# A change to a kernel

A Trainium2 kernel in Tile. Each change is traced through the code before it is run; then its result is given, and at the end why.

## The inputs

From the reference program:

~~~python
kernel_name = 'mk_cond_seq_d2_seqx_r4_4bc551'
~~~

The reference program's inputs, by name, type and shape:

~~~text
x: float32 [2, 1024, 288]
cond_1152: float32 [2, 288]
L0_cond_W_qkv: float32 [288, 864]
L0_cond_b_qkv: float32 [864]
L0_cond_W_proj: float32 [288, 288]
L0_cond_b_proj: float32 [288]
L0_cond_W_fc1: float32 [288, 1152]
L0_cond_b_fc1: float32 [1152]
L0_cond_W_fc2: float32 [1152, 288]
L0_cond_b_fc2: float32 [288]
L0_cond_W_ada: float32 [288, 1728]
L0_cond_b_ada: float32 [1728]
L1_cond_qkv_w: float32 [288, 864]
L1_cond_qkv_b: float32 [864]
L1_cond_proj_w: float32 [288, 288]
L1_cond_proj_b: float32 [288]
L1_cond_fc1_w: float32 [288, 1152]
L1_cond_fc1_b: float32 [1152]
L1_cond_fc2_w: float32 [1152, 288]
L1_cond_fc2_b: float32 [288]
L1_cond_ada_w: float32 [288, 1728]
L1_cond_ada_b: float32 [1728]
~~~

## The kernel

This version passes the check below. Parts that the changes do not touch are left out, as marked.

~~~python
from contextlib import ExitStack
import concourse.bass as bass
import concourse.tile as tile
from concourse import mybir
from concourse.masks import make_identity
from concourse._compat import with_exitstack
F32 = mybir.dt.float32
F32R = mybir.dt.float32r
BF16 = mybir.dt.bfloat16
I32 = mybir.dt.int32
AF = mybir.ActivationFunctionType
ALU = mybir.AluOpType
AX = mybir.AxisListType
B, T, C = 2, 1024, 288
H, D = 16, 18
FF = 1152
NT = T // 128
NF = FF // 128
EPS = 1e-6
SCALE = float(D) ** -0.5
SLOT = 2688
NSLOT = 8
VW = 320
PASSES = [
# ... lines 25 to 35 left out
    def __init__(self, g):
        self.g, self.done, self.value = g, False, None
    def step(self):
        if not self.done:
            try:
                next(self.g)
            except StopIteration as e:
                self.done, self.value = True, e.value
@with_exitstack
def tile_dit2(ctx: ExitStack, tc: tile.TileContext, x, cond, *rest):
# ... lines 46 to 48 left out
    W = [dict(zip(names, rest[10 * l : 10 * l + 10])) for l in range(2)]
    const = ctx.enter_context(tc.tile_pool(name="const", bufs=1))
    slots = ctx.enter_context(tc.tile_pool(name="slots", bufs=NSLOT))
    work = ctx.enter_context(tc.tile_pool(name="work", bufs=2))
    psum = ctx.enter_context(tc.tile_pool(name="psum", bufs=2, space=bass.MemoryType.PSUM))
    dram = ctx.enter_context(tc.tile_pool(name="dram", bufs=1, space=bass.MemoryType.DRAM))
    def slot(shape, dt, name):
        return slots.tile(shape, dt, tag="slot", name=name)
    def ps_s(name):
        return psum.tile([128, 1024], F32, tag="S", name=name)
    def ps_t(name):
        return psum.tile([128, 512], F32, tag="T", name=name)
    def ps_m(name):
        return psum.tile([128, 512], F32, tag="M", name=name)
    def stg(shape, dt, name):
        return work.tile(shape, dt, tag="stg", name=name, bufs=4)
    def t288(name):
        return work.tile([128, C], F32, tag="t288", name=name, bufs=3)
    def dma(out, in_):
        if out.dtype == F32R:
            out = out.bitcast(F32)
        if in_.dtype == F32R:
            in_ = in_.bitcast(F32)
        nc.sync.dma_start(out=out, in_=in_)
    ident = const.tile([128, 128], F32, name="ident")
    make_identity(nc, ident)
    pbuf = const.tile([128, 2, 4, 512], F32, name="pbuf")
    qbuf = const.tile([128, 4, T], F32R, name="qbuf")
    kbuf = const.tile([128, 4, 2, T], F32R, name="kbuf")
# ... lines 78 to 85 left out
    od = [dram.tile([T, C], F32, name=f"od{b}") for b in range(B)]
    xs = [dram.tile([T, C], F32, name=f"xs{b}") for b in range(B)]
    csil = const.tile([97, 3, B], F32, name="csil")
    adad = [dram.tile([B, 6, C], F32, name=f"adad{l}") for l in range(2)]
    def prep_cond():
        c6 = work.tile([6, 96], F32, name="c6")
        dma(out=c6, in_=cond.rearrange("b (k p) -> (b k) p", p=96))
        pc = ps_m("pc")
        nc.tensor.transpose(pc[:96, :6], c6, ident[:6, :6])
        ce = work.tile([96, 6], F32, name="ce")
        nc.scalar.activation(ce, pc[:96, :6], AF.Exp, scale=-1.0)
        cd = work.tile([96, 6], F32, name="cd")
        nc.vector.tensor_scalar(cd, ce, 1.0, None, ALU.add)
        cr = work.tile([96, 6], F32, name="cr")
        nc.vector.reciprocal(cr, cd)
        nc.vector.memset(csil, 1.0)
        nc.vector.tensor_tensor(
            csil[:96].rearrange("p k b -> p b k"),
            cr.rearrange("p (b k) -> p b k", b=B),
            pc[:96, :6].rearrange("p (b k) -> p b k", b=B),
            ALU.mult,
        )
    def ada_rows(l, c0, n):
        wa = slot([97, 3, n * C], F32, f"wa{l}{c0}")
        cols = slice(c0 * C, (c0 + n) * C)
        dma(out=wa[:96], in_=W[l]["W_ada"][:, cols].rearrange("(k p) n -> p k n", p=96))
        dma(out=wa[96:97, 2, :], in_=W[l]["b_ada"][cols].unsqueeze(0))
        row = slot([B, n, C], F32, f"adarow{l}{c0}")
        for i in range(n):
            comp = c0 + i
            pa = ps_m(f"pa{l}{comp}")
            for k in range(3):
                kr = 97 if k == 2 else 96
                nc.tensor.matmul(
                    pa[:B, :C],
                    csil[:kr, k, :],
                    wa[:kr, k, i * C : (i + 1) * C],
                    start=(k == 0),
                    stop=(k == 2),
                )
            nc.vector.tensor_scalar(
                row[:, i, :], pa[:B, :C], 1.0 if comp % 3 == 1 else 0.0, None, ALU.add
            )
        dma(out=adad[l][:, c0 : c0 + n, :], in_=row)
    def ada_load(l, c0, n, b):
        ad = work.tile([128, n, C], F32, tag=f"ada{c0}", name=f"ada{l}{c0}{b}")
        dma(
            out=ad.rearrange("p c n -> p (c n)"),
            in_=adad[l][b, c0 : c0 + n, :].rearrange("c n -> (c n)").partition_broadcast(128),
        )
        return ad
    def copy(eng, out, in_):
        if eng == "a":
            nc.scalar.copy(out, in_)
        elif eng == "v":
            nc.vector.tensor_copy(out, in_)
        else:
            nc.gpsimd.tensor_copy(out, in_)
    def sub(eng, out, a, b):
        (nc.vector if eng == "v" else nc.gpsimd).tensor_tensor(out, a, b, ALU.subtract)
    def load_stack(w, c0, n, name, eng="gg", raw=None, wt=None):
        if raw is None:
            raw = slot([128, 5, n], F32, name + "r")
        for dst, r0, k, s0 in (
            (0, 0, 128, 0),
            (1, 0, 128, 128),
            (2, 0, 32, 256),
            (2, 32, 96, 0),
            (3, 0, 128, 96),
# ... lines 155 to 165 left out
    def load_fc2(w, name, eng="gg"):
        raw = slot([128, NF, C], F32, name + "r")
        dma(out=raw, in_=w.rearrange("(k p) n -> p k n", p=128))
        wh = slot([128, NF, C], F32R, name + "h")
        wl = slot([128, NF, C], F32R, name + "l")
        copy(eng[0], wh, raw)
        sub(eng[1], wl, raw, wh.bitcast(F32))
        return wh, wl
    def bcast_bias(v, c0, name):
        t = work.tile([128, C], F32, tag="bias", name=name, bufs=2)
        dma(out=t, in_=v[c0 : c0 + C].partition_broadcast(128))
        return t
    def ln_stats(xt, mv, name):
        st = work.tile([128, 6], F32, tag="st", name="st" + name)
        nc.vector.bn_stats(st, xt)
        nc.vector.bn_aggr(mv, st)
    def ln_rstd(mv, n, name):
        v = work.tile([128, n], F32, tag=f"v{n}", name="v" + name)
        nc.vector.tensor_scalar(v, mv[:, :, 1], EPS, None, ALU.add)
        y = work.tile([128, n], F32, tag=f"y{n}", name="y" + name)
        nc.vector.tensor_scalar(y.bitcast(I32), v.bitcast(I32), 1, None, ALU.arith_shift_right)
        nc.vector.tensor_scalar(
            y.bitcast(I32), y.bitcast(I32), -1, 0x5F3759DF, ALU.mult, ALU.add
        )
        nc.vector.tensor_scalar(v, v, -0.5, None, ALU.mult)
        for i in range(3):
            a = work.tile([128, n], F32, tag=f"a{n}", name=f"a{i}" + name)
            nc.vector.tensor_tensor(a, y, y, ALU.mult)
            nc.vector.tensor_tensor(a, a, v, ALU.mult)
            nc.vector.scalar_tensor_tensor(y, a, 1.5, y, ALU.add, ALU.mult)
        return y
    def ln_apply(xt, mean, rs, sc1, sh, name):
        t = t288("lt" + name)
        nc.vector.scalar_tensor_tensor(t, xt, mean, sc1, ALU.subtract, ALU.mult)
        h = t288("lh" + name)
        nc.vector.scalar_tensor_tensor(h, t, rs, sh, ALU.mult, ALU.add)
        return h
    def split(src, name):
        sp = work.tile([128, 640], F32R, tag="sp", name="sp" + name, bufs=4)
        spf = sp.bitcast(F32)
        nc.scalar.copy(sp[:, 0:C], src)
        nc.vector.tensor_tensor(sp[:, C : 2 * C], src, spf[:, 0:C], ALU.subtract)
        nc.gpsimd.tensor_copy(sp[:, 576:640], spf[:, 224:288])
        return spf
    def transpose(spf, dst, name, ev):
        pt = ps_s("pt" + name)
        for i in range(5):
            nc.tensor.transpose(pt[:, 128 * i : 128 * (i + 1)], spf[:, 128 * i : 128 * (i + 1)], ident)
        pv = pt[:, 0:640].rearrange("p (k t) -> p k t", t=128)
        if len(dst.shape) == 4:
            pv = pv.rearrange("p k (i r) -> p k i r", r=16)
        copy(ev, dst, pv)
    def split_transpose(src, dst, name, ev):
        transpose(split(src, name), dst, name, ev)
    def phase_q(l, b, L):
        src = x[b] if l == 0 else xs[b]
        hT = [slot([128, 5, 512], F32R, f"hT{l}{b}{i}") for i in range(2)]
        V = slot([128, NT, VW], F32, f"V{l}{b}")
        nc.gpsimd.memset(V, 1.0)
        L.V[b] = V
        qks = dram.tile([32, 2, D, T], F32R, name=f"qks{l}{b}")
        L.qks[b] = qks
        for i in range(NT):
            nm = f"q{l}{b}{i}"
            if i % 4 == 0:
                mv = work.tile([128, 4, 2], F32, tag="mv4", name=f"mv{l}{b}{i}")
                xq = []
                for j in range(4):
                    xt = work.tile([128, C], F32, tag="xt", name=f"xt{nm}{j}", bufs=4)
                    dma(out=xt, in_=src[(i + j) * 128 : (i + j + 1) * 128, :])
                    ln_stats(xt, mv[:, j, :], f"{nm}{j}")
                    xq.append(xt)
                rs = ln_rstd(mv, 4, nm)
            j = i % 4
            h = ln_apply(
                xq[j], mv[:, j, 0:1], rs[:, j : j + 1], L.msa[b][:, 1, :], L.msa[b][:, 0, :], nm
            )
            split_transpose(h, hT[i // 4][:, :, (i % 4) * 128 : (i % 4) * 128 + 128], nm, "va"[i % 2])
            yield
        for half in range(2):
            for mt in (0, 2, 1, 3, 4):
                m0 = mt * 126
                mm = min(126, 2 * C - m0)
                wt, wo = (L.wqk0, m0) if mt < 3 else (L.wqk1, m0 - 378)
                pq = ps_m(f"pq{l}{b}{half}{mt}")
                for n, (xa, wa, kr) in enumerate(PASSES):
                    nc.tensor.matmul(
                        pq[:mm, :],
                        wt[:kr, wa, wo : wo + mm],
# ... lines 255 to 287 left out
    LEAD = 11
    def phase_a(l, L):
        nblk = B * 8
        pairs = {}
        mx = {}
        acc = {}
        P = {}
        def load_pair(b, p):
            qt, kt = qbuf[:, p % 4], kbuf[:, p % 4]
            qks = L.qks[b]
            h = 2 * p
            dma(out=qt[0:72, :], in_=qks[h : h + 2].rearrange("h a d t -> (h a d) t"))
            dma(out=qt[72:108, :], in_=qks[h : h + 2, 0])
            for e in range(2):
                ks = qks[16 + h + e]
                r, r2 = 36 * e, 72 + 18 * e
                dma(out=kt[r : r + 18, e, :], in_=ks[0])
                dma(out=kt[r + 18 : r + 36, e, :], in_=ks[0])
                dma(out=kt[r2 : r2 + 18, e, :], in_=ks[1])
            pairs[(b, p)] = (qt, kt)
        def blk(n):
            return n // 8, (n % 8) // 2, n % 2
        later = []
        def s_tile(s, e):
            n, i = divmod(s, 8)
            b, g, half = blk(n)
            if i == 0 and e == 0:
                mx[n] = work.tile([128, 16], F32, tag="mx", name=f"mx{l}{n}", bufs=3)
            qt, pp = divmod(i, 2)
            qst, kt = pairs[(b, 2 * g + pp)]
            tl = ps_s(f"S{l}{s}{e}")
            q0 = half * 512 + qt * 128
            for c in range(2):
                nc.tensor.matmul(
                    tl[:, 512 * c : 512 * c + 512],
                    qst[0:108, q0 : q0 + 128],
                    kt[0:108, e, 512 * c : 512 * c + 512],
                    start=True,
                    stop=True,
                )
            col = 4 * (2 * pp + e) + qt
            nc.vector.tensor_reduce(mx[n][:, col : col + 1], tl, AX.X, ALU.max)
            if i == 7 and e == 1:
                later.append(lambda: max_rows(n))
        def max_rows(n):
            b, g, half = blk(n)
            pm = ps_m(f"pm{l}{n}")
            nc.tensor.transpose(pm[:16, :128], mx[n], ident)
            mr = work.tile([16, 128], F32R, tag="mr", name=f"mr{l}{n}")
            nc.vector.tensor_scalar(mr, pm[:16, :128], -1.0, None, ALU.mult)
            for i in range(2):
                dma(
                    out=pairs[(b, 2 * g + i)][0][108:110, half * 512 : half * 512 + 512],
                    in_=mr[8 * i : 8 * i + 8, :],
                )
        def st_pair(s, pp):
            n, kt_i = divmod(s, 8)
            b, g, half = blk(n)
            p = P[s] = pbuf[:, s % 2]
            qst, kt = pairs[(b, 2 * g + pp)]
            for e in range(2):
                tl = ps_t(f"T{l}{s}{pp}{e}")
                nc.tensor.matmul(
                    tl,
                    kt[0:110, e, kt_i * 128 : kt_i * 128 + 128],
                    qst[0:110, half * 512 : half * 512 + 512],
                    start=True,
                    stop=True,
                )
                nc.scalar.activation(p[:, 2 * pp + e, :], tl, AF.Exp, scale=SCALE)
        def av_step(s):
            n, kt_i = divmod(s, 8)
            b, g, half = blk(n)
            if kt_i == 0:
                acc[n] = ps_m(f"av{l}{n}")
            p = P.pop(s)
            for j in range(4):
                h = 4 * g + j
                nc.tensor.matmul(
                    acc[n][32 * j : 32 * j + 32, :],
                    L.V[b][:, kt_i, 19 * h : 19 * h + 32],
                    p[:, j, :],
                    start=(kt_i == 0),
                    stop=(kt_i == 7),
                )
            if kt_i == 7:
                ot = stg([128, 512], F32, f"ot{l}{n}")
                nc.scalar.copy(ot, acc.pop(n))
                later.append(lambda: finish(n, ot))
        def finish(n, ot):
# ... lines 378 to 384 left out
            rd = work.tile([128, 4, 4], F32, tag="rd", name=f"rd{l}{n}")
            nc.vector.reciprocal(rd, pv[:, :, :, D])
            on = work.tile([128, C], F32, tag="ox", name=f"on{l}{n}")
# ... lines 388 to 400 left out
        nsteps = nblk * 8
        for t in range(-LEAD, nsteps + 1):
            s = t + LEAD
            if t == -LEAD:
                for p in range(4):
                    load_pair(0, p)
            elif s % 16 == 12 and s > 16:
                q = 2 * (s // 16) + 2
                if q < 16:
                    for i in range(2):
                        load_pair((q + i) // 8, (q + i) % 8)
            todo, later = later, []
            if 0 <= t < nsteps:
                st_pair(t, 0)
            for f in todo:
                f()
            if s < nsteps:
                s_tile(s, 0)
                s_tile(s, 1)
            if 0 <= t < nsteps:
                st_pair(t, 1)
            if 0 < t:
                av_step(t - 1)
            yield t
        for f in later:
            f()
    def gate_bias(l, b, L):
        g1 = work.tile([128, C], F32, tag="gb1", name=f"gb1{l}{b}", bufs=1)
        nc.gpsimd.tensor_tensor(g1, L.gate[b][:, 0, :], L.bp, ALU.mult)
        g2 = work.tile([128, C], F32, tag="gb2", name=f"gb2{l}{b}", bufs=1)
        nc.gpsimd.tensor_tensor(g2, L.mlp[b][:, 2, :], L.b2, ALU.mult)
        L.gb[b] = (g1, g2)
    def mlp_front(l, b, L, q, rows, osrc):
        if q == 0:
            gate_bias(l, b, L)
        h2 = qflat[:, 1280 * (q % 2) : 1280 * (q % 2) + 1280].rearrange("p (k t) -> p k t", k=5)
        mv = work.tile([128, 2, 2], F32, tag="mv2", name=f"mv2{l}{b}{q}")
        x2, xin, so, sh = [], [], [], []
        nms = [f"p{l}{b}{q}{i}" for i in range(2)]
        for i, nm in enumerate(nms):
            xt = work.tile([128, C], F32, tag="xt", name="xt" + nm, bufs=4)
            dma(out=xt, in_=rows[i])
            nc.gpsimd.tensor_tensor(xt, xt, L.gb[b][0], ALU.add)
            xin.append(xt)
            x2.append(work.tile([128, C], F32, tag="x2", name="x2" + nm, bufs=4))
            so.append(split(osrc(i), "o" + nm))
        yield
        oT = []
        for i, nm in enumerate(nms):
            oT.append(work.tile([128, 5, 128], F32R, tag="oT", name="oT" + nm))
            transpose(so[i], oT[i], "o" + nm, "v")
            yield
        for i, nm in enumerate(nms):
            pp = ps_m("pp" + nm)
            for n, (xa, wa, kr) in enumerate(PASSES):
                nc.tensor.matmul(
                    pp[:, :C], oT[i][:kr, xa, :], L.wp[:kr, wa, :], start=(n == 0), stop=(n == 6)
                )
            t = t288("pt" + nm)
            nc.vector.tensor_tensor(t, pp[:, :C], L.gate[b][:, 0, :], ALU.mult)
            nc.vector.tensor_tensor(x2[i], t, xin[i], ALU.add)
            ln_stats(x2[i], mv[:, i, :], nm)
            if i == 0:
                yield
        rs = ln_rstd(mv, 2, f"p{l}{b}{q}")
        for i, nm in enumerate(nms):
            h = ln_apply(
                x2[i], mv[:, i, 0:1], rs[:, i : i + 1], L.mlp[b][:, 1, :], L.mlp[b][:, 0, :], nm
            )
            sh.append(split(h, "h" + nm))
            nc.gpsimd.tensor_tensor(x2[i], x2[i], L.gb[b][1], ALU.add)
        yield
        for i, nm in enumerate(nms):
            transpose(sh[i], h2[:, :, i * 128 : i * 128 + 128], "h" + nm, "a")
            if i == 0:
                yield
        return h2, x2
    def mlp_back(l, b, L, q, h2, x2, dst):
        gelu = AF.Gelu_apprx_tanh if l == 0 else AF.Gelu
        gh = slot([128, NF, 256], F32R, f"gh{l}{b}{q}")
        gl = slot([128, NF, 256], F32R, f"gl{l}{b}{q}")
        for m in range(NF):
            pf = ps_t(f"pf{l}{b}{q}{m}")
            wt = L.w1[m // 3]
            mo = (m % 3) * 128
            for n, (xa, wa, kr) in enumerate(PASSES):
                nc.tensor.matmul(
                    pf[:, :256],
                    wt[:kr, wa, mo : mo + 128],
                    h2[:kr, xa, :],
                    start=(n == 0),
                    stop=(n == 6),
                )
            g = stg([128, 256], F32, f"g{l}{b}{q}{m}")
            bias = L.b1[:, m : m + 1]
            nc.scalar.activation(g, pf[:, :256], gelu, bias=bias)
            nc.scalar.activation(gh[:, m, :], pf[:, :256], gelu, bias=bias)
            nc.vector.tensor_tensor(gl[:, m, :], g, gh[:, m, :].bitcast(F32), ALU.subtract)
            yield
        pz = ps_s(f"pz{l}{b}{q}")
        terms = [(k, g, w) for k in range(NF) for g, w in ((gh, L.w2h), (gh, L.w2l), (gl, L.w2h))]
        for i in range(2):
            po = pz[:, 512 * i : 512 * i + C]
            for n, (k, g, w) in enumerate(terms):
                nc.tensor.matmul(
                    po, g[:, k, i * 128 : i * 128 + 128], w[:, k, :], start=(n == 0), stop=(n == 26)
                )
                if n % 9 == 8 and n < 26:
                    yield
            t = t288(f"zt{l}{b}{q}{i}")
            nc.vector.tensor_tensor(t, po, L.mlp[b][:, 2, :], ALU.mult)
            y = t288(f"y{l}{b}{q}{i}")
            nc.vector.tensor_tensor(y, t, x2[i], ALU.add)
            dma(out=dst[i], in_=y)
            if i == 0:
                yield
    def rows0(t, b, q):
        return [t[b][(2 * q + i) * 128 : (2 * q + i + 1) * 128, :] for i in range(2)]
    def front0(b, q, L):
        def osrc(i):
            ox = work.tile([128, C], F32, tag="ox", name=f"ox{b}{q}{i}")
            dma(out=ox, in_=rows0(od, b, q)[i])
            return ox
        return mlp_front(0, b, L, q, rows0(x, b, q), osrc)
    QPARTS = (0, 1, 0, 1, 0, 2)
    KPARTS = (0, 0, 1, 1, 2, 0)
    def make_masks():
        mq = slot([8, 16 * 256], BF16, "mq")
        m1 = slot([8, 8, 32], F32, "m1")
        nc.vector.tensor_copy(m1, ident[:8, :8].unsqueeze(2).to_broadcast([8, 8, 32]))
        nc.vector.tensor_copy(
            mq.rearrange("p (h n) -> p h n", h=16),
            m1.rearrange("p i r -> p (i r)").unsqueeze(1).to_broadcast([8, 16, 256]),
        )
        mk = slot([10, 16 * 256], BF16, "mk")
        nc.vector.memset(mk, 1.0)
        nc.vector.tensor_scalar(mk[:8], mq, -1.0, 1e30, ALU.add, ALU.mult)
        md = [dram.tile([n, 16 * 256], BF16, name=f"md{n}") for n in (8, 10)]
        dma(out=md[0], in_=mq)
        dma(out=md[1], in_=mk)
        return md
    def phase_q1(b, qtr, L):
        hT = qflat[:, 2560:3840].rearrange("p (k t) -> p k t", k=5)
        sp = []
        for i in range(2):
            nm = f"r{b}{qtr}{i}"
            xt = work.tile([128, C], F32, tag="xt", name="xt" + nm, bufs=4)
            t0 = qtr * 256 + i * 128
            dma(out=xt, in_=xs[b][t0 : t0 + 128, :])
            mv = work.tile([128, 1, 2], F32, tag="mv1", name="mv" + nm)
            ln_stats(xt, mv[:, 0, :], nm)
            rs = ln_rstd(mv, 1, nm)
            h = ln_apply(xt, mv[:, 0, 0:1], rs, L.msa[b][:, 1, :], L.msa[b][:, 0, :], nm)
            sp.append(split(h, nm))
        yield
        for i in range(2):
            dst = hT.rearrange("p k (i o r) -> p o k i r", i=8, o=2)[:, i]
            transpose(sp[i], dst, f"r{b}{qtr}{i}", "va"[i])
        yield
        qkd = dram.tile([32, 3, D, 256], BF16, name=f"qkd{b}{qtr}")
        vd = L.vd[b]
        L.qkd[b, qtr] = qkd
        for mt in range(7):
            mm = min(126, 3 * C - mt * 126)
            wt, wo = L.wqkv[mt // 2], (mt % 2) * 126
            pq = ps_m(f"pq{b}{qtr}{mt}")
            for n, (xa, wa, kr) in enumerate(PASSES):
                nc.tensor.matmul(
                    pq[:mm, :256],
                    wt[:kr, wa, wo : wo + mm],
                    hT[:kr, xa, :],
                    start=(n == 0),
                    stop=(n == 6),
                )
            nm = f"{b}{qtr}{mt}"
            bq = L.bqkv[:mm, mt : mt + 1]
            full = stg([128, 256], F32, "f" + nm)
            nc.scalar.activation(full[:mm], pq[:mm, :256], AF.Identity, bias=bq)
            u0, nu = mt * 7, mm // D
            nqk = max(0, min(nu, 32 - u0))
            if nqk < nu:
                v0 = nqk * D
                dma(out=vd[u0 + nqk - 32 : u0 + nu - 32, :, 256 * qtr : 256 * qtr + 256], in_=full[v0:mm])
            if nqk:
                mq = nqk * D
                bb = stg([128, 3, 256], BF16, "b" + nm)
                nc.scalar.activation(bb[:mq, 0, :], pq[:mq, :256], AF.Identity, bias=bq[:mq])
                r1 = stg([128, 256], F32, "r1" + nm)
                nc.vector.tensor_tensor(r1[:mq], full[:mq], bb[:mq, 0, :], ALU.subtract)
                nc.scalar.copy(bb[:mq, 1, :], r1[:mq])
                nc.gpsimd.tensor_tensor(bb[:mq, 2, :], r1[:mq], bb[:mq, 1, :], ALU.subtract)
                for k in range(3):
                    dma(out=qkd[u0 : u0 + nqk, k], in_=bb[:mq, k, :])
            yield
    kturn = [0]
    def kview(dt):
        i = kturn[0] % 2
        kturn[0] += 1
        t = kbuf[:, 2 * i : 2 * i + 2].rearrange("p a e t -> p (a e t)")
        return t.bitcast(dt)
    def phase_v1(b, L):
        vt = kview(F32).rearrange("p (h n) -> p h n", h=16)
# ... lines 603 to 609 left out
        L.V = pbuf.rearrange("p o b c -> p o (b c)").rearrange("p o (r c d) -> p o r c d", r=16, c=4)
        for r in range(0, 32, 4):
# ... lines 612 to 617 left out
            else:
                nc.vector.tensor_copy(dst, pv)
            yield
    def phase_a1(b, qtr, L, md):
        qkd = L.qkd[b, qtr]
        nm = f"{b}{qtr}"
        kv = kview(BF16).rearrange("p (w h n) -> p w h n", w=2, h=16)
        st = []
        for w, parts in enumerate((QPARTS, KPARTS)):
            t = kv[:, w]
            for k, part in enumerate(parts):
                dma(
                    out=t[18 * k : 18 * k + 18],
                    in_=qkd[16 * w : 16 * w + 16, part].rearrange("h d n -> d h n"),
                )
            dma(out=t[108 : 116 + 2 * w].rearrange("p h n -> p (h n)"), in_=md[w])
            st.append(t.rearrange("p h (i r) -> p (h i) r", r=32))
        qs, ks = st
        yield
        mrow = []
        for o in range(2):
            on = f"{nm}{o}"
            mx = work.tile([128, 16], F32, tag="mx1", name="mx" + on)
            for half in range(2):
                ps = ps_s(f"s{half}" + on)
                for i in range(8):
                    r = 16 * o + 8 * half + i
                    nc.tensor.matmul(
                        ps[:, 128 * i : 128 * i + 128],
                        qs[0:116, :, r],
                        ks[0:116, :, r],
                        start=True,
                        stop=True,
                    )
                nc.vector.tensor_reduce(
                    mx[:, 8 * half : 8 * half + 8], ps.rearrange("p (g n) -> p g n", n=128), AX.X, ALU.max
                )
                if half:
                    mh = work.tile([128, 2, 16], BF16, tag="mh", name="mh" + on)
                    nc.vector.tensor_scalar(mh[:, 0, :], mx, -1.0, None, ALU.mult)
                    nc.vector.scalar_tensor_tensor(
                        mh[:, 1, :], mx, -1.0, mh[:, 0, :], ALU.mult, ALU.subtract
                    )
                    for k in range(2):
                        dma(out=qs[116 + k : 117 + k, :, 16 * o : 16 * o + 16], in_=mh[:, k, :])
                yield
        av = [None, None]
        P = {}
        res = []
        def av_step(o, m):
            if m == 0:
                av[o] = ps_m(f"av{nm}{o}")
            for j in range(4):
                nc.tensor.matmul(
                    av[o][32 * j : 32 * j + 32, 128 * m : 128 * m + 128],
                    L.V[:, o, 4 * m + j, qtr, :],
                    P[o, m][:, 128 * j : 128 * j + 128],
                    start=True,
                    stop=True,
                )
            if m == 3:
                ot = stg([128, 512], F32, f"ot{nm}{o}")
                nc.scalar.copy(ot, av[o])
                av[o] = ot
        def finish(o):
# ... lines 683 to 689 left out
            rd = work.tile([128, 16], F32, tag="rd1", name="rd" + on)
            nc.vector.reciprocal(rd, pj[:, :, D])
            ox = work.tile([128, C], F32, tag="ox", name="ox" + on)
# ... lines 693 to 721 left out
        return res
    def rows1(t, b, qtr):
        v = t[b].rearrange("(h r) c -> h r c", r=64)
        return [v[:, 8 * g : 8 * g + 8, :] for g in (2 * qtr, 2 * qtr + 1)]
    def load_q_weights(l, L):
        w = W[l]
        L.wqk0 = load_stack(w["W_qkv"], 0, 378, f"wqk0{l}", "av")
        L.wqk1 = load_stack(w["W_qkv"], 378, 198, f"wqk1{l}", "av")
        L.wv = load_stack(w["W_qkv"], 576, 288, f"wv{l}", "ag")
        L.bqk = work.tile([128, 5], F32, tag="bqk", name=f"bqk{l}", bufs=1)
        dma(
            out=L.bqk[:126, 0:4], in_=w["b_qkv"][0:504].rearrange("(m p) -> p m", p=126)
        )
        dma(out=L.bqk[:72, 4:5], in_=w["b_qkv"][504:576].unsqueeze(1))
        L.bv = bcast_bias(w["b_qkv"], 2 * C, "bv")
    def load_q_weights1(L):
        w = W[1]
        L.wqkv = []
        for i in range(4):
            n = min(252, 864 - 252 * i)
            raw = pflat[:, 1280 * (i % 3) : 1280 * (i % 3) + 5 * n].rearrange("p (k n) -> p k n", k=5)
            wt = kbuf[:, i].rearrange("p e t -> p (e t)")[:, : 7 * n].rearrange("p (k n) -> p k n", k=7)
            L.wqkv.append(load_stack(w["W_qkv"], 252 * i, n, f"wqkv{i}", "ag", raw, wt))
        L.bqkv = work.tile([128, 7], F32, tag="bqkv", name="bqkv", bufs=1)
        dma(out=L.bqkv[:126, 0:6], in_=w["b_qkv"][0:756].rearrange("(m p) -> p m", p=126))
        dma(out=L.bqkv[:108, 6:7], in_=w["b_qkv"][756:864].unsqueeze(1))
    def load_p_weights(l, L, eng):
        w = W[l]
        L.wp = load_stack(w["W_proj"], 0, C, f"wp{l}", eng)
        L.bp = bcast_bias(w["b_proj"], 0, "bp")
        yield
        L.w1 = []
        for i in range(3):
            L.w1.append(load_stack(w["W_fc1"], 384 * i, 384, f"w1{l}{i}", eng))
            yield
        L.w2h, L.w2l = load_fc2(w["W_fc2"], f"w2{l}", eng)
        L.b1 = work.tile([128, NF], F32, tag="b1", name=f"b1{l}", bufs=1)
        dma(out=L.b1, in_=w["b_fc1"].rearrange("(m p) -> p m", p=128))
        L.b2 = bcast_bias(w["b_fc2"], 0, "b2")
    def drain(g):
        while True:
            try:
                next(g)
            except StopIteration as e:
                return e.value
    def weave(*gens):
        gens = [(g if isinstance(g, Gen) else Gen(g), n) for g, n in gens]
        while not all(g.done for g, _ in gens):
            for g, n in gens:
                for _ in range(n):
                    g.step()
        return [g.value for g, _ in gens]
    prep_cond()
    L = L0 = Block()
    L.V, L.qks, L.gb = [None] * B, [None] * B, [None] * B
    ada_rows(0, 0, 3)
    load_q_weights(0, L)
    L.msa = [ada_load(0, 0, 2, b) for b in range(B)]
    drain(phase_q(0, 0, L))
    ada_rows(0, 3, 3)
    L.gate = [ada_load(0, 2, 1, b) for b in range(B)]
    L.mlp = [ada_load(0, 3, 3, b) for b in range(B)]
    A = phase_a(0, L)
    PE, ACT = mybir.EngineType.PE, mybir.EngineType.Activation
    order = tc.manual_schedule(engines={PE})
    order.__enter__()
    Q = phase_q(0, 1, L)
# ... lines 789 to 793 left out
    pw = load_p_weights(0, L, "gg")
    P0 = [(b, q) for b in range(B) for q in range(4)]
    fr = Gen(front0(0, 0, L))
    for t in A:
        if t in (66, 74, 82, 98, 106):
            next(pw, None)
        if t == 10:
            ada_rows(1, 0, 3)
            ada_rows(1, 3, 3)
        if t == 12:
            md = make_masks()
        if t >= 120:
            fr.step()
    order.__exit__(None, None, None)
    order = tc.manual_schedule(engines={PE, ACT})
    order.__enter__()
    def run(pattern, **gens):
        for c in pattern.replace(" ", ""):
            if gens[c] is not None:
                gens[c].step()
        for c, g in gens.items():
            while c != "A" and g is not None and not g.done:
                g.step()
    L = L1 = Block()
    L.gb = [None] * B
    L.qkd = {}
    L.vd = [dram.tile([16, D, T], F32, name=f"vd{b}") for b in range(B)]
    load_q_weights1(L1)
    run("", F=fr)
    for i, (b, q) in enumerate(P0):
        bk = Gen(mlp_back(0, b, L0, q, *fr.value, rows0(xs, b, q)))
        fr = Gen(front0(*P0[i + 1], L0)) if i < 7 else None
        if i == 2:
            L1.msa = [ada_load(1, 0, 2, b) for b in range(B)]
        qn = Gen(phase_q1(*P0[i - 2], L1)) if i >= 2 else None
        run("FBBFFQBBFBFBBQBBQ QBFQBQFBQBQBQB", B=bk, F=fr, Q=qn)
    pw = Gen(load_p_weights(1, L, "ag"))
    for i in (6, 7):
        run("QQWQQWQQWQQWQ", Q=Gen(phase_q1(*P0[i], L)), W=pw)
    L.gate = [ada_load(1, 2, 1, b) for b in range(B)]
    L.mlp = [ada_load(1, 3, 3, b) for b in range(B)]
    def attn(i):
        def g():
            b, q = P0[i]
            if q == 0:
                yield from phase_v1(b, L)
            return (yield from phase_a1(b, q, L, md))
        return Gen(g())
    def front1(i, ox):
        b, q = P0[i]
        return Gen(mlp_front(1, b, L, q, rows1(xs, b, q), lambda k: ox[k]))
    an = [attn(i) for i in range(8)]
    run("", X=an[0])
    fr = front1(0, an[0].value)
    run("AAAAAAAA FFF AA F A F AA F A F AAA", A=an[1], F=fr)
    for i, (b, q) in enumerate(P0):
        bk = Gen(mlp_back(1, b, L, q, *fr.value, rows1(out, b, q)))
        pv = an[i + 1] if i < 7 else None
        ac = an[i + 2] if i < 6 else None
        pre = "A" * (9 if i == 2 else 1)
        if pv is not None:
            bk.step()
            run("X", X=pv)
            fr = front1(i + 1, pv.value)
        else:
            fr = None
        run(pre + "BBFB AFF BABF ABF ABB BABA FF BAABAABAABA", A=ac, B=bk, F=fr)
    order.__exit__(None, None, None)
_INS = [
    "x",
# ... lines 864 to 885 left out
_OUTS = [((2, 1024, 288), "float32")]
def kernel(**inputs):
# ... lines 888 to 894 left out
    for name in _INS:
        a = _np.ascontiguousarray(inputs[name])
        arrays[f"in_{name}_dram"] = a
        args.append(nc.dram_tensor(f"in_{name}_dram", a.shape, _mybir.dt.from_np(a.dtype), kind="ExternalInput").ap())
    for i, (shape, dtype) in enumerate(_OUTS):
        dt = _mybir.dt.from_np(_np.dtype(dtype))
        args.append(nc.dram_tensor(f"out_{i}_dram", shape, dt, kind="ExternalOutput").ap())
# ... lines 902 to 907 left out
~~~

## The check

Each version is built for the chip and then run in the instruction-level simulator with its race detector on. The run must end, and the outputs must be finite and agree with the reference within bounds. A version can fail by a data race, a semaphore race, a deadlock, NaN or inf, wrong values, a read of memory that it has not written, or a refusal by the build. The simulator fills memory that was never written with NaN and refuses most reads of bytes that still belong to an earlier tile. Tile gives a tile its slot at its first write; tiles of one tag take their slots in the order in which the code first writes them, while other ready work may be reordered; a deadlock over slots is found when the kernel is built.

## Change 1, to the kernel above

~~~diff
--- before.py
+++ after.py
@@ -55,11 +55,11 @@
     def slot(shape, dt, name):
         return slots.tile(shape, dt, tag="slot", name=name)
     def ps_s(name):
-        return psum.tile([128, 1024], F32, tag="S", name=name)
+        return psum.tile([128, 512], F32, tag="S", name=name, bufs=3)
     def ps_t(name):
-        return psum.tile([128, 512], F32, tag="T", name=name)
+        return psum.tile([128, 512], F32, tag="T", name=name, bufs=3)
     def ps_m(name):
-        return psum.tile([128, 512], F32, tag="M", name=name)
+        return psum.tile([128, 512], F32, tag="M", name=name, bufs=2)
     def stg(shape, dt, name):
         return work.tile(shape, dt, tag="stg", name=name, bufs=4)
     def t288(name):
@@ -110,23 +110,24 @@
         cols = slice(c0 * C, (c0 + n) * C)
         dma(out=wa[:96], in_=W[l]["W_ada"][:, cols].rearrange("(k p) n -> p k n", p=96))
         dma(out=wa[96:97, 2, :], in_=W[l]["b_ada"][cols].unsqueeze(0))
-        row = slot([B, n, C], F32, f"adarow{l}{c0}")
-        for i in range(n):
-            comp = c0 + i
-            pa = ps_m(f"pa{l}{comp}")
-            for k in range(3):
-                kr = 97 if k == 2 else 96
+        pa = ps_m(f"pa{l}{c0}")
+        for k in range(3):
+            kr = 97 if k == 2 else 96
+            for i in range(n):
                 nc.tensor.matmul(
-                    pa[:B, :C],
+                    pa[32 * i : 32 * i + B, :C],
                     csil[:kr, k, :],
                     wa[:kr, k, i * C : (i + 1) * C],
                     start=(k == 0),
                     stop=(k == 2),
                 )
+        for i in range(n):
+            comp = c0 + i
+            row = work.tile([B, C], F32, tag="t288", name=f"adarow{l}{comp}", bufs=3)
             nc.vector.tensor_scalar(
-                row[:, i, :], pa[:B, :C], 1.0 if comp % 3 == 1 else 0.0, None, ALU.add
+                row, pa[32 * i : 32 * i + B, :C], 1.0 if comp % 3 == 1 else 0.0, None, ALU.add
             )
-        dma(out=adad[l][:, c0 : c0 + n, :], in_=row)
+            dma(out=adad[l][:, comp, :], in_=row)
     def ada_load(l, c0, n, b):
         ad = work.tile([128, n, C], F32, tag=f"ada{c0}", name=f"ada{l}{c0}{b}")
         dma(
@@ -207,16 +208,18 @@
         nc.vector.tensor_tensor(sp[:, C : 2 * C], src, spf[:, 0:C], ALU.subtract)
         nc.gpsimd.tensor_copy(sp[:, 576:640], spf[:, 224:288])
         return spf
-    def transpose(spf, dst, name, ev):
-        pt = ps_s("pt" + name)
-        for i in range(5):
-            nc.tensor.transpose(pt[:, 128 * i : 128 * (i + 1)], spf[:, 128 * i : 128 * (i + 1)], ident)
-        pv = pt[:, 0:640].rearrange("p (k t) -> p k t", t=128)
-        if len(dst.shape) == 4:
-            pv = pv.rearrange("p k (i r) -> p k i r", r=16)
-        copy(ev, dst, pv)
-    def split_transpose(src, dst, name, ev):
-        transpose(split(src, name), dst, name, ev)
+    def transpose(sps, dst, name, evs):
+        for n, k0 in enumerate((0, 2, 4)):
+            nk = min(2, 5 - k0)
+            pt = ps_s(f"pt{name}{k0}")
+            for k in range(nk):
+                for i in range(2):
+                    c = 256 * k + 128 * i
+                    k1 = 128 * (k0 + k)
+                    nc.tensor.transpose(pt[:, c : c + 128], sps[i][:, k1 : k1 + 128], ident)
+            pv = pt[:, 0 : 256 * nk].rearrange("p (k t) -> p k t", k=nk)
+            copy(evs[n], dst[:, k0 : k0 + nk, :], pv)
+            yield
     def phase_q(l, b, L):
         src = x[b] if l == 0 else xs[b]
         hT = [slot([128, 5, 512], F32R, f"hT{l}{b}{i}") for i in range(2)]
@@ -240,8 +243,12 @@
             h = ln_apply(
                 xq[j], mv[:, j, 0:1], rs[:, j : j + 1], L.msa[b][:, 1, :], L.msa[b][:, 0, :], nm
             )
-            split_transpose(h, hT[i // 4][:, :, (i % 4) * 128 : (i % 4) * 128 + 128], nm, "va"[i % 2])
-            yield
+            sp = split(h, nm)
+            if i % 2 == 0:
+                sp0 = sp
+                continue
+            p = (i % 4) // 2
+            yield from transpose((sp0, sp), hT[i // 4][:, :, 256 * p : 256 * p + 256], nm, "vav")
         for half in range(2):
             for mt in (0, 2, 1, 3, 4):
                 m0 = mt * 126
@@ -308,31 +315,32 @@
         def blk(n):
             return n // 8, (n % 8) // 2, n % 2
         later = []
-        def s_tile(s, e):
+        def s_tile(s, e, c):
             n, i = divmod(s, 8)
             b, g, half = blk(n)
-            if i == 0 and e == 0:
-                mx[n] = work.tile([128, 16], F32, tag="mx", name=f"mx{l}{n}", bufs=3)
+            if i == 0 and e == 0 and c == 0:
+                mx[n] = work.tile([128, 2, 16], F32, tag="mx", name=f"mx{l}{n}", bufs=3)
             qt, pp = divmod(i, 2)
             qst, kt = pairs[(b, 2 * g + pp)]
-            tl = ps_s(f"S{l}{s}{e}")
             q0 = half * 512 + qt * 128
-            for c in range(2):
-                nc.tensor.matmul(
-                    tl[:, 512 * c : 512 * c + 512],
-                    qst[0:108, q0 : q0 + 128],
-                    kt[0:108, e, 512 * c : 512 * c + 512],
-                    start=True,
-                    stop=True,
-                )
             col = 4 * (2 * pp + e) + qt
-            nc.vector.tensor_reduce(mx[n][:, col : col + 1], tl, AX.X, ALU.max)
-            if i == 7 and e == 1:
+            tl = ps_s(f"S{l}{s}{e}{c}")
+            nc.tensor.matmul(
+                tl,
+                qst[0:108, q0 : q0 + 128],
+                kt[0:108, e, 512 * c : 512 * c + 512],
+                start=True,
+                stop=True,
+            )
+            nc.vector.tensor_reduce(mx[n][:, c, col : col + 1], tl, AX.X, ALU.max)
+            if i == 7 and e == 1 and c == 1:
                 later.append(lambda: max_rows(n))
         def max_rows(n):
             b, g, half = blk(n)
             pm = ps_m(f"pm{l}{n}")
-            nc.tensor.transpose(pm[:16, :128], mx[n], ident)
+            m2 = work.tile([128, 16], F32, tag="m2", name=f"m2{l}{n}")
+            nc.vector.tensor_tensor(m2, mx[n][:, 0], mx[n][:, 1], ALU.max)
+            nc.tensor.transpose(pm[:16, :128], m2, ident)
             mr = work.tile([16, 128], F32R, tag="mr", name=f"mr{l}{n}")
             nc.vector.tensor_scalar(mr, pm[:16, :128], -1.0, None, ALU.mult)
             for i in range(2):
@@ -340,21 +348,21 @@
                     out=pairs[(b, 2 * g + i)][0][108:110, half * 512 : half * 512 + 512],
                     in_=mr[8 * i : 8 * i + 8, :],
                 )
-        def st_pair(s, pp):
+        def st_tile(s, pp, e):
             n, kt_i = divmod(s, 8)
             b, g, half = blk(n)
-            p = P[s] = pbuf[:, s % 2]
+            if pp == 0 and e == 0:
+                P[s] = pbuf[:, s % 2]
             qst, kt = pairs[(b, 2 * g + pp)]
-            for e in range(2):
-                tl = ps_t(f"T{l}{s}{pp}{e}")
-                nc.tensor.matmul(
-                    tl,
-                    kt[0:110, e, kt_i * 128 : kt_i * 128 + 128],
-                    qst[0:110, half * 512 : half * 512 + 512],
-                    start=True,
-                    stop=True,
-                )
-                nc.scalar.activation(p[:, 2 * pp + e, :], tl, AF.Exp, scale=SCALE)
+            tl = ps_t(f"T{l}{s}{pp}{e}")
+            nc.tensor.matmul(
+                tl,
+                kt[0:110, e, kt_i * 128 : kt_i * 128 + 128],
+                qst[0:110, half * 512 : half * 512 + 512],
+                start=True,
+                stop=True,
+            )
+            nc.scalar.activation(P[s][:, 2 * pp + e, :], tl, AF.Exp, scale=SCALE)
         def av_step(s):
             n, kt_i = divmod(s, 8)
             b, g, half = blk(n)
@@ -410,17 +418,16 @@
                     for i in range(2):
                         load_pair((q + i) // 8, (q + i) % 8)
             todo, later = later, []
-            if 0 <= t < nsteps:
-                st_pair(t, 0)
-            for f in todo:
-                f()
-            if s < nsteps:
-                s_tile(s, 0)
-                s_tile(s, 1)
-            if 0 <= t < nsteps:
-                st_pair(t, 1)
-            if 0 < t:
-                av_step(t - 1)
+            for k in range(4):
+                if k == 2:
+                    if 0 < t:
+                        av_step(t - 1)
+                    for f in todo:
+                        f()
+                if 0 <= t < nsteps:
+                    st_tile(t, k // 2, k % 2)
+                if s < nsteps:
+                    s_tile(s, k // 2, k % 2)
             yield t
         for f in later:
             f()
@@ -443,25 +450,27 @@
             nc.gpsimd.tensor_tensor(xt, xt, L.gb[b][0], ALU.add)
             xin.append(xt)
             x2.append(work.tile([128, C], F32, tag="x2", name="x2" + nm, bufs=4))
-            so.append(split(osrc(i), "o" + nm))
+            so.append(osrc(i))
         yield
-        oT = []
-        for i, nm in enumerate(nms):
-            oT.append(work.tile([128, 5, 128], F32R, tag="oT", name="oT" + nm))
-            transpose(so[i], oT[i], "o" + nm, "v")
-            yield
+        so = [split(so[i], "o" + nms[i]) for i in range(2)]
+        yield
+        oT = work.tile([128, 5, 256], F32R, tag="oT", name="oT" + nms[0], bufs=1)
+        yield from transpose(so, oT, "o" + nms[0], "vvv")
         for i, nm in enumerate(nms):
             pp = ps_m("pp" + nm)
             for n, (xa, wa, kr) in enumerate(PASSES):
                 nc.tensor.matmul(
-                    pp[:, :C], oT[i][:kr, xa, :], L.wp[:kr, wa, :], start=(n == 0), stop=(n == 6)
+                    pp[:, :C],
+                    oT[:kr, xa, 128 * i : 128 * i + 128],
+                    L.wp[:kr, wa, :],
+                    start=(n == 0),
+                    stop=(n == 6),
                 )
             t = t288("pt" + nm)
             nc.vector.tensor_tensor(t, pp[:, :C], L.gate[b][:, 0, :], ALU.mult)
             nc.vector.tensor_tensor(x2[i], t, xin[i], ALU.add)
             ln_stats(x2[i], mv[:, i, :], nm)
-            if i == 0:
-                yield
+            yield
         rs = ln_rstd(mv, 2, f"p{l}{b}{q}")
         for i, nm in enumerate(nms):
             h = ln_apply(
@@ -470,10 +479,7 @@
             sh.append(split(h, "h" + nm))
             nc.gpsimd.tensor_tensor(x2[i], x2[i], L.gb[b][1], ALU.add)
         yield
-        for i, nm in enumerate(nms):
-            transpose(sh[i], h2[:, :, i * 128 : i * 128 + 128], "h" + nm, "a")
-            if i == 0:
-                yield
+        yield from transpose(sh, h2, "h" + nms[0], "aaa")
         return h2, x2
     def mlp_back(l, b, L, q, h2, x2, dst):
         gelu = AF.Gelu_apprx_tanh if l == 0 else AF.Gelu
@@ -497,10 +503,9 @@
             nc.scalar.activation(gh[:, m, :], pf[:, :256], gelu, bias=bias)
             nc.vector.tensor_tensor(gl[:, m, :], g, gh[:, m, :].bitcast(F32), ALU.subtract)
             yield
-        pz = ps_s(f"pz{l}{b}{q}")
         terms = [(k, g, w) for k in range(NF) for g, w in ((gh, L.w2h), (gh, L.w2l), (gl, L.w2h))]
         for i in range(2):
-            po = pz[:, 512 * i : 512 * i + C]
+            po = ps_s(f"pz{l}{b}{q}{i}")[:, :C]
             for n, (k, g, w) in enumerate(terms):
                 nc.tensor.matmul(
                     po, g[:, k, i * 128 : i * 128 + 128], w[:, k, :], start=(n == 0), stop=(n == 26)
@@ -527,37 +532,41 @@
     def make_masks():
         mq = slot([8, 16 * 256], BF16, "mq")
         m1 = slot([8, 8, 32], F32, "m1")
-        nc.vector.tensor_copy(m1, ident[:8, :8].unsqueeze(2).to_broadcast([8, 8, 32]))
-        nc.vector.tensor_copy(
+        nc.gpsimd.tensor_copy(m1, ident[:8, :8].unsqueeze(2).to_broadcast([8, 8, 32]))
+        nc.gpsimd.tensor_copy(
             mq.rearrange("p (h n) -> p h n", h=16),
             m1.rearrange("p i r -> p (i r)").unsqueeze(1).to_broadcast([8, 16, 256]),
         )
         mk = slot([10, 16 * 256], BF16, "mk")
-        nc.vector.memset(mk, 1.0)
-        nc.vector.tensor_scalar(mk[:8], mq, -1.0, 1e30, ALU.add, ALU.mult)
+        nc.gpsimd.memset(mk, 1.0)
+        nc.gpsimd.tensor_scalar(mk[:8], mq, -1.0, 1e30, ALU.add, ALU.mult)
         md = [dram.tile([n, 16 * 256], BF16, name=f"md{n}") for n in (8, 10)]
         dma(out=md[0], in_=mq)
         dma(out=md[1], in_=mk)
         return md
     def phase_q1(b, qtr, L):
         hT = qflat[:, 2560:3840].rearrange("p (k t) -> p k t", k=5)
+        h = []
+        mv = work.tile([128, 2, 2], F32, tag="mv2", name=f"mvr{b}{qtr}")
+        xq = []
+        src = xs[b][256 * qtr : 256 * qtr + 256].rearrange("(o i r) c -> o i r c", o=2, i=8)
+        for i in range(2):
+            nm = f"r{b}{qtr}{i}"
+            xt = work.tile([128, C], F32, tag="xt", name="xt" + nm, bufs=4)
+            for j in range(4):
+                dma(out=xt[32 * j : 32 * j + 32], in_=src[:, 4 * i + j])
+            ln_stats(xt, mv[:, i, :], nm)
+            xq.append(xt)
+        yield
+        rs = ln_rstd(mv, 2, f"r{b}{qtr}")
         sp = []
         for i in range(2):
             nm = f"r{b}{qtr}{i}"
-            xt = work.tile([128, C], F32, tag="xt", name="xt" + nm, bufs=4)
-            t0 = qtr * 256 + i * 128
-            dma(out=xt, in_=xs[b][t0 : t0 + 128, :])
-            mv = work.tile([128, 1, 2], F32, tag="mv1", name="mv" + nm)
-            ln_stats(xt, mv[:, 0, :], nm)
-            rs = ln_rstd(mv, 1, nm)
-            h = ln_apply(xt, mv[:, 0, 0:1], rs, L.msa[b][:, 1, :], L.msa[b][:, 0, :], nm)
+            h = ln_apply(xq[i], mv[:, i, 0:1], rs[:, i : i + 1], L.msa[b][:, 1, :], L.msa[b][:, 0, :], nm)
             sp.append(split(h, nm))
         yield
-        for i in range(2):
-            dst = hT.rearrange("p k (i o r) -> p o k i r", i=8, o=2)[:, i]
-            transpose(sp[i], dst, f"r{b}{qtr}{i}", "va"[i])
-        yield
-        qkd = dram.tile([32, 3, D, 256], BF16, name=f"qkd{b}{qtr}")
+        yield from transpose(sp, hT, f"r{b}{qtr}", "vav")
+        qkd = dram.tile([2, 3, D, 16, 256], BF16, name=f"qkd{b}{qtr}")
         vd = L.vd[b]
         L.qkd[b, qtr] = qkd
         for mt in range(7):
@@ -589,8 +598,15 @@
                 nc.vector.tensor_tensor(r1[:mq], full[:mq], bb[:mq, 0, :], ALU.subtract)
                 nc.scalar.copy(bb[:mq, 1, :], r1[:mq])
                 nc.gpsimd.tensor_tensor(bb[:mq, 2, :], r1[:mq], bb[:mq, 1, :], ALU.subtract)
-                for k in range(3):
-                    dma(out=qkd[u0 : u0 + nqk, k], in_=bb[:mq, k, :])
+                for w in range(2):
+                    h0, h1 = max(u0, 16 * w), min(u0 + nqk, 16 * w + 16)
+                    if h0 < h1:
+                        r0, r1 = (h0 - u0) * D, (h1 - u0) * D
+                        for k in range(3):
+                            dma(
+                                out=qkd[w, k, :, h0 - 16 * w : h1 - 16 * w, :].rearrange("d h n -> h d n"),
+                                in_=bb[r0:r1, k, :],
+                            )
             yield
     kturn = [0]
     def kview(dt):
@@ -626,22 +642,18 @@
         for w, parts in enumerate((QPARTS, KPARTS)):
             t = kv[:, w]
             for k, part in enumerate(parts):
-                dma(
-                    out=t[18 * k : 18 * k + 18],
-                    in_=qkd[16 * w : 16 * w + 16, part].rearrange("h d n -> d h n"),
-                )
+                dma(out=t[18 * k : 18 * k + 18], in_=qkd[w, part])
             dma(out=t[108 : 116 + 2 * w].rearrange("p h n -> p (h n)"), in_=md[w])
             st.append(t.rearrange("p h (i r) -> p (h i) r", r=32))
         qs, ks = st
         yield
-        mrow = []
         for o in range(2):
             on = f"{nm}{o}"
             mx = work.tile([128, 16], F32, tag="mx1", name="mx" + on)
-            for half in range(2):
+            for half in range(4):
                 ps = ps_s(f"s{half}" + on)
-                for i in range(8):
-                    r = 16 * o + 8 * half + i
+                for i in range(4):
+                    r = 16 * o + 4 * half + i
                     nc.tensor.matmul(
                         ps[:, 128 * i : 128 * i + 128],
                         qs[0:116, :, r],
@@ -650,9 +662,9 @@
                         stop=True,
                     )
                 nc.vector.tensor_reduce(
-                    mx[:, 8 * half : 8 * half + 8], ps.rearrange("p (g n) -> p g n", n=128), AX.X, ALU.max
-                )
-                if half:
+                    mx[:, 4 * half : 4 * half + 4], ps.rearrange("p (g n) -> p g n", n=128), AX.X, ALU.max
+                )
+                if half == 3:
                     mh = work.tile([128, 2, 16], BF16, tag="mh", name="mh" + on)
                     nc.vector.tensor_scalar(mh[:, 0, :], mx, -1.0, None, ALU.mult)
                     nc.vector.scalar_tensor_tensor(
@@ -660,7 +672,8 @@
                     )
                     for k in range(2):
                         dma(out=qs[116 + k : 117 + k, :, 16 * o : 16 * o + 16], in_=mh[:, k, :])
-                yield
+                if half % 2:
+                    yield
         av = [None, None]
         P = {}
         res = []
@@ -802,11 +815,8 @@
             ada_rows(1, 3, 3)
         if t == 12:
             md = make_masks()
-        if t >= 120:
+        if t >= 117:
             fr.step()
-    order.__exit__(None, None, None)
-    order = tc.manual_schedule(engines={PE, ACT})
-    order.__enter__()
     def run(pattern, **gens):
         for c in pattern.replace(" ", ""):
             if gens[c] is not None:
@@ -826,10 +836,13 @@
         if i == 2:
             L1.msa = [ada_load(1, 0, 2, b) for b in range(B)]
         qn = Gen(phase_q1(*P0[i - 2], L1)) if i >= 2 else None
-        run("FBBFFQBBFBFBBQBBQ QBFQBQFBQBQBQB", B=bk, F=fr, Q=qn)
+        run("FQ BBB FQ BB FFF BQQQ FF BBBQQQ F BBQQ FFF BQBQ BB", B=bk, F=fr, Q=qn)
+    order.__exit__(None, None, None)
+    order = tc.manual_schedule(engines={PE, ACT})
+    order.__enter__()
     pw = Gen(load_p_weights(1, L, "ag"))
     for i in (6, 7):
-        run("QQWQQWQQWQQWQ", Q=Gen(phase_q1(*P0[i], L)), W=pw)
+        run("QQWQQQWQQWQQWQQWQ", Q=Gen(phase_q1(*P0[i], L)), W=pw)
     L.gate = [ada_load(1, 2, 1, b) for b in range(B)]
     L.mlp = [ada_load(1, 3, 3, b) for b in range(B)]
     def attn(i):
@@ -845,7 +858,7 @@
     an = [attn(i) for i in range(8)]
     run("", X=an[0])
     fr = front1(0, an[0].value)
-    run("AAAAAAAA FFF AA F A F AA F A F AAA", A=an[1], F=fr)
+    run("AAAAA FF AAA FFF AA FFF AA FFF AAA", A=an[1], F=fr)
     for i, (b, q) in enumerate(P0):
         bk = Gen(mlp_back(1, b, L, q, *fr.value, rows1(out, b, q)))
         pv = an[i + 1] if i < 7 else None
@@ -857,7 +870,7 @@
             fr = front1(i + 1, pv.value)
         else:
             fr = None
-        run(pre + "BBFB AFF BABF ABF ABB BABA FF BAABAABAABA", A=ac, B=bk, F=fr)
+        run("F" + pre[1:] + "ABFAA BB FFF B AA B FF BBB BB AA B AA F B AA FFF AA B A B A", A=ac, B=bk, F=fr)
     order.__exit__(None, None, None)
 _INS = [
     "x",
~~~

### Trace

1. The diff, hunk by hunk.
 - PSUM pools: S becomes [128,512] with 3 buffers, T gets 3, M stays at 2.
 - `ada_rows`: one M tile takes three groups at partitions 0, 32 and 64; rows move from tag "slot" to "t288".
 - `transpose`: a generator over pairs of blocks, three S tiles.
 - `phase_q`: transposes two row blocks at a time.
 - `phase_a`: S tiles per `c`, `mx` [128,2,16], new `m2`, T tiles one by one, `av_step` ahead of `todo`.
 - `mlp_front`: loads `ox` one step before the split; `oT` [128,5,256], one buffer.
 - `mlp_back`: one S tile per `i`.
 - `make_masks`: moves to GpSimd.
 - `phase_q1`: permuted row loads, `mv2`, `qkd` [2,3,D,16,256].
 - `phase_a1`: four S tiles per `o`; `mrow` is gone.
 - Driver: front starts at t=117, new run patterns, ACT manual order starts later.

2. PSUM space. A [128,512] F32 tile is 2048 bytes, one bank. S 3 + T 3 + M 2 = 8 banks. The previous layout was 2*2 + 2 + 2 = 8. The pool fits exactly.

3. `ada_rows`. Do three interleaved groups in one bank clear each other? Outputs are `pa[32 * i : 32 * i + B, :C]`, i = 0, 1, 2, so quadrants 0, 1, 2. The Trainium skill's PSUM page says a start flag clears bits over the bank times the quadrants written, and groups in different quadrants are independent. For k=0 all three start; for k=2 all stop. The three DVE reads come after, and Tile orders them. `row` is [2,288] and `adad[l][:, comp, :]` is [2,288]; all six components are written. Closed.

4. `transpose`. For k0=0, nk=2: columns 0, 128, 256, 384, ending at 512. For k0=4, nk=1: columns 0 and 128, view [128,1,256]. Destination `dst[:, k0 : k0 + nk, :]` is 256 wide for hT slices, `oT` and `h2`. Blocks 0–4 are all copied. Every printed caller uses `yield from`, so the body is consumed. In `phase_q`, i=1 gives p=0 and i=3 gives p=1, covering 512 columns of each hT. Closed.

5. `phase_a`. Loop k = 0..3 calls `s_tile(s, k // 2, k % 2)`, covering e, c in {0,1}. `mx` is created at e=c=0, and over i=0..7 the columns 4*(2pp+e)+qt fill 16 for each c. `max_rows` is queued at i=7, e=1, c=1: s=8n+7, t=8n-4, run at t=8n-3, three steps ahead of the first `st_tile` of block n at t=8n. `P[s]` is set at pp=e=0 before use, and `av_step(t - 1)` reads the other `pbuf` half. M tiles: av(n) ends with its copy at t=8n+8, av(n+1) begins at t=8n+9, then finish follows; at most two are live for the printed uses. Closed; finish is partly left out.

6. Front start at t=117. S tiles end with s=127, t=116, so transposes find tag S free of scores. The five `next(pw)` calls end at t=106, so `L.bp` and `L.b2` exist. The front has 12 steps, t=117..128. `h2` for q=0 is qflat 0:1280, which is pairs slots 0 and 1. Their last readers are blocks 12 and 13, t<112; blocks 14 and 15 use slots 2 and 3. Closed.

7. Tag "ox", two buffers. Could a later tile be first written before the deferred split? In layer 0, step 1 at t=117 loads two, step 2 at t=118 splits both; finish(14) comes at t=121. In layer 1, "AAAAA FF" has A steps: load, then two score steps per `o`, before the AV part that ends in finish; the split follows. In the loop, F, A, B, F leaves one load step between, and for i=2 nine A steps, of which `phase_v1` supplies at least eight. No third `ox` tile falls between by these counts.

8. Other tags. `sp` 4: the front holds two, `phase_q1` two, and `sh` follows the transposes of `so`. `xt` 4: two plus two. `mv2` 2: one each. `x2` 4 is unchanged. `oT` has one front at a time. `stg` 4: full, bb, r1 within one step. t288 rows are written and sent with no yield. Each PE order is the code order, and liveness never exceeds the buffers, so no cycle arises.

9. Token order in `phase_q1`. `src` is (o i r), token 128o+16i+r. `xt[32 * j : 32 * j + 32]` takes `src[:, 4 * i + j]`, so row 32j+16o+r of tile i goes to column 128i+32j+16o+r. The old mapping put that token at 32i'+16o+r with i'=4i+j. Equal. The [32,C] against [2,16,C] DMA has equal counts in the same order. Closed.

10. `qkd`. For mt=2, u0=14, nqk=7: w=0 gives heads 14–15, rows 0–36; w=1 gives 16–20, rows 36–126. For mt=4, u0=28, nqk=4: w=1, heads 12–15. All 32 units and three parts are written before `qkd[w, part]` is read. Does `r0, r1 = ...` spoil the tile named `r1`? Its last use, the GpSimd subtract, is above the assignment, and the next trip makes a new tile. Closed.

11. `phase_a1`. Half 0..3 gives r = 16o..16o+15 in fours, `mx` columns 4*half..+4, and the yields stay two per `o`. No printed line reads `mrow`; part of the function is left out.

12. SBUF. Large items in bytes: slots 8*10752=86016; pbuf 16384, qbuf 16384, kbuf 32768; ident and csil 544; t288 3456; stg 8192; ada 13824; bias 2304; xt 4608; sp 10240; ox 2304; x2 4608; oT 5120; gb 2304. Sum 209056. Small printed tags, rounded to 32 bytes, come to about 3712, total 212768 against about 208 KiB. Growth is mx +192 and m2 +128, less mv1, v1, y1, a1 at 256: +64. `oT` is 5120 before and after. Lines 78 to 85 are left out, so the total cannot be finished; the margin is thin but the growth is tiny.

13. `mlp_back` and `make_masks`. `po` holds one of three S banks over its 27 matmuls; `t` reads it before the next `i`. GpSimd touches only SBUF: ident, m1, mq, mk, on partitions 0–9, one core's share.

14. Weighing. No printed access fails. The riskiest new access is the split of `ox` a step after its load, closed by the pattern order in step 7. What remains is the thin SBUF margin and the pacing of Q in left-out lines. The forecast is a pass.

Verdict before the run: it passes the check (chance of passing: 80 in 100).

### Result

The version passed the check.

## Why change 1 passed

A near version read memory that it had not written, or went out of bounds:

~~~text
RuntimeError: Attempt to read data for sbuf tensor mx00_685 (id: 124) accessed memory that's partially uninitialized
~~~

From that version to this one:

~~~diff
--- before.py
+++ after.py
@@ -319,5 +319,5 @@
             n, i = divmod(s, 8)
             b, g, half = blk(n)
-            if i == 0 and e == 0:
+            if i == 0 and e == 0 and c == 0:
                 mx[n] = work.tile([128, 2, 16], F32, tag="mx", name=f"mx{l}{n}", bufs=3)
             qt, pp = divmod(i, 2)
~~~

The two versions differ only in the guard in `s_tile`, and the call now runs once per `c`. The passing line is `if i == 0 and e == 0 and c == 0:`, so each block `n` gets one `mx` tile. At i=0, e=0, c=0 the tile is made and column 0 of half 0 is written; the call with c=1 writes column 0 of half 1 in the same tile. Over i=0..7 and both `e`, `col = 4 * (2 * pp + e) + qt` takes 16 values for each `c`, so all 32 columns are written before `max_rows` reads `mx[n][:, 0]` and `mx[n][:, 1]`.

The near version lacks `and c == 0`. At i=0, e=0, c=1 it rebinds `mx[n]` to a fresh tile. The maximum for c=0, column 0 stays in the abandoned tile, so `[:, 0, 0:1]` of the new one is never written. The message names `mx00_685`, which fits `f"mx{l}{n}"` with l=0, n=0, and says "partially uninitialized". The reader is likely the `tensor_tensor` into `m2`; the message does not name the instruction.

The deciding rule: a new `work.tile` call makes a new tile, and every column that the `tensor_tensor` into `m2` reads must be written in that one.

The trace in hindsight. The forecast was right. Step 5 decided it: `mx` is made at e=c=0 and 16 columns fill for each `c`, which is what the near version breaks. Step 14 instead ranked the `ox` split as riskiest; the near run does not bear on that.

The recount gives 8 banks, 12 front steps, 209056 + 3712 = 212768 bytes against about 208 KiB, and growth of 64.

Steps 5, 7 and 11 rest partly on left-out lines of `finish`, `phase_v1` and `phase_a1`; step 6 on the unprinted `qflat`; step 12 on lines left out of the sum. The pass settles, for the build and the simulator, the SBUF margin and the pacing of Q. It settles nothing about a chip, where this was not run.

To carry over. When a loop index moves out of a helper into its callers, check that a tile made under a first-trip guard tests the new index too, and count that every column read later was written in the tile that is finally bound.
